# A change to a kernel

A Trainium2 kernel in raw Bass. Each change is traced through the code before it is run; then its result is given, and at the end why.

## The inputs

From the reference program:

~~~python
kernel_name = 'mk_adj_resnorm_d1_adj_1024_81715f'
_drawn_inputs = setup_inputs
def setup_inputs(seed: int = 0):
    np.random.seed(seed)
    _w = jnp.asarray
    def _rec_inputs():
        import jax
        import jax.numpy as jnp
        _gk = jax.random.key(seed)
        x = -0.0002422 + 1 * jax.random.normal(jax.random.fold_in(_gk, 1), (128, 64, 1024), jnp.float32)
        _a = jax.random.bernoulli(jax.random.fold_in(_gk, 2), 0.0625, (128, 64, 64))
        _a = jnp.logical_or(_a, jnp.swapaxes(_a, -1, -2))
        _a = jnp.logical_or(_a, jnp.eye(64, dtype=bool))
        adj = _a.astype(jnp.int32)
        return x, adj
    x, adj = _rec_inputs()
    def _L0_gnn_setup():
        import jax, jax.numpy as jnp
        import numpy as np
        IN_DIM = 1024
        OUT_DIM = 1024
        BATCH = 256
        NUM_OBJS = 100
        key = jax.random.key(seed)
        k1, k2, k3, k4, k5 = jax.random.split(key, 5)
        stdv = 1.0 / np.sqrt(OUT_DIM)
        feature = jax.random.normal(k1, (BATCH, NUM_OBJS, IN_DIM), dtype=jnp.float32)
        graph = jax.random.randint(k2, (BATCH, NUM_OBJS, NUM_OBJS), 0, 2, dtype=jnp.int32)
        weight = jax.random.uniform(k3, (IN_DIM, OUT_DIM), dtype=jnp.float32, minval=-stdv, maxval=stdv)
        wq = jax.random.uniform(k4, (IN_DIM, OUT_DIM), dtype=jnp.float32, minval=-stdv, maxval=stdv)
        wk = jax.random.uniform(k5, (IN_DIM, OUT_DIM), dtype=jnp.float32, minval=-stdv, maxval=stdv)
        return {'feature': feature, 'graph': graph, 'weight': weight, 'wq': wq, 'wk': wk}
    _L0_gnn_all = _L0_gnn_setup()
    _L0_gnn_in = {k: v for k, v in _L0_gnn_all.items() if k in ('weight', 'wq', 'wk', )}
    del _L0_gnn_all
    return {
        "x": x,
        "adj": adj,
        "L0_gnn_weight": _L0_gnn_in["weight"],
        "L0_gnn_wq": _L0_gnn_in["wq"],
        "L0_gnn_wk": _L0_gnn_in["wk"],
    }
def setup_inputs(seed=0):
    import zlib
    import numpy as np
    out = dict(_drawn_inputs(seed))
    spreads = {}
    factors = {}
    for name, (base, spread) in spreads.items():
        noise = np.random.default_rng([zlib.crc32(name.encode()), seed]).standard_normal(out[name].shape)
        drawn = base * np.exp(spread * noise) if base else spread * noise
        out[name] = jnp.asarray(drawn.astype(out[name].dtype))
    for name, factor in factors.items():
        out[name] = (out[name] * factor).astype(out[name].dtype)
    return out
~~~

## The kernel

This version passes the check below. Parts that the changes do not touch are left out, as marked.

~~~python
import concourse.bass as bass
from concourse import mybir
from contextlib import ExitStack
P = 128
D = 1024
NODES = 64
SGS = 8
ROWS = 8192
TILES = 4
GROUPS = ROWS // (TILES * P)
C = D // P
H = 512
HALF = 4
PAIRS = SGS * TILES
EPS = 1e-5
BYTES = 4
KIB = 1024
B11, B21, B22, B12 = range(4)
P1, P2, P6, P7, P4, P5, P3 = range(7)
ORDER = [P1, P2, P6, P7, P5, P4, P3]
OP_B11, OP_B21, OP_T2, OP_T3, OP_T1, OP_T4, OP_B22 = range(7)
C11, C21, C12, C22 = range(4)
def graph_attention_resnorm(nc: bass.Bass, x, x_t, adj_t, w_v, wq_t, wk_t, out):
# ... lines 24 to 26 left out
    ALU = mybir.AluOpType
    ACT = mybir.ActivationFunctionType
    X = mybir.AxisListType.X
    ctx = ExitStack()
    with ctx:
        base = (nc.sbuf_base + 31) // 32 * 32
        def place(name, shape, dtype, at):
            size = BYTES
            for n in shape[1:]:
                size *= n
            assert base + at + size <= nc.sbuf_usable_end, name
            return nc.alloc_sbuf_tensor_at(name, shape, dtype, offset=base + at)
        mc = [place(f"mc{k}", [P, 2, HALF, H], f32r, 16 * KIB * k) for k in range(7)]
        mc_raw = [place(f"mc_raw{k}", [P, 2, HALF, H], f32, 16 * KIB * k) for k in range(7)]
        w_land = place("w_land", [P, 16, H], f32, 0)
        wq0 = place("wq0", [P, 2, C, H], f32r, 32 * KIB)
        wk_front = place("wk_front", [P, 6, 2, D], f32r, 64 * KIB)
# ... lines 44 to 51 left out
        op_raw = place("op_raw", [P, 2, 2, TILES, H], f32, 144 * KIB)
        y1 = place("y1", [P, HALF, H], f32, 176 * KIB)
        y2 = place("y2", [P, HALF, H], f32, 184 * KIB)
        y3 = place("y3", [P, HALF, H], f32, 192 * KIB)
        y4 = place("y4", [P, HALF, H], f32, 210 * KIB)
        t2_raw = place("t2_raw", [P, TILES, H], f32, 200 * KIB)
        adj_int = place("adj_int", [P, 8, NODES], i32, 208 * KIB)
        edge = place("edge", [P, 8, NODES], f32, 208 * KIB)
        score = place("score", [P, 8, NODES], f32, 208 * KIB)
        wv_s2 = place("wv_s2", [P, HALF, H], f32, 200 * KIB)
        xp = place("xp", [P, 2, 4, H], f32, 112 * KIB)
        tp = place("tp", [P, 4, H], f32, 128 * KIB)
        us = [place("u0", [P, 3, H], f32, 136 * KIB), place("u1", [P, 3, H], f32, 186 * KIB)]
        vop = place("vop", [P, 7, 2, H], f32r, 144 * KIB)
        rows = [place("rows0", [P, 2, D], f32, 176 * KIB), place("rows1", [P, 2, D], f32, 200 * KIB)]
        v21 = place("v21", [P, H], f32, 184 * KIB)
        at = place("at", [P, 2, 2, NODES], f32, 212 * KIB)
        small = 218 * KIB
        peak = place("peak", [P, 8], f32, small)
        total = place("total", [P, 8], f32, small + 32)
        inv_total = place("inv_total", [P, 8], f32, small + 64)
        stats = place("stats", [P, 2, 2, 2, 6], f32, small + 96)
        mean_var = place("mean_var", [P, 2, 2, 2], f32, small + 288)
        var_eps = place("var_eps", [P, 2, 2], f32, small + 320)
        rstd = place("rstd", [P, 2, 2], f32, small + 352)
        shift = place("shift", [P, 2, 2], f32, small + 384)
        minus_half = place("minus_half", [P, 1], f32, small + 416)
        psum = ctx.enter_context(nc.psum_tensor("psum", [P, 8, H], f32))
        score_sum = psum[:, 7, :].rearrange("p (t n) -> p t n", t=8)
        attn_d = nc.dram_tensor("attn_d", (SGS, P, 8, NODES), f32, kind="Internal").ap()
        GRAPHS = [slice(0, NODES), slice(NODES, 2 * NODES)]
        ALL = 4 * 7 * SGS
        def sem(name):
            return ctx.enter_context(nc.semaphore(name))
        def wait(eng, semaphore, count):
            if count > 0:
                eng.wait_ge(semaphore, count)
        w_landed = [sem(f"w_landed{n}") for n in range(16)]
        w_hi_split, w_lo_split = sem("w_hi_split"), sem("w_lo_split")
        m_done, m_copied, wq1_front_read = sem("m_done"), sem("m_copied"), sem("wq1_front_read")
# ... lines 92 to 94 left out
        op_hi, op_ready, prod_done = sem("op_hi"), sem("op_ready"), sem("prod_done")
        t2_half, t2_done, t_added = sem("t2_half"), sem("t2_done"), sem("t_added")
        p1_copied, u2_copied, u3_copied = sem("p1_copied"), sem("u2_copied"), sem("u3_copied")
        c11_ready, c21_ready, c22_ready, c12_ready = sem("c11_ready"), sem("c21_ready"), sem("c22_ready"), sem("c12_ready")
        scored, scores_read = sem("scored"), sem("scores_read")
        adj_loaded, edge_ready, softmax_step = sem("adj_loaded"), sem("edge_ready"), sem("softmax_step")
        shifted, exp_done, weighted = sem("shifted"), sem("exp_done"), sem("weighted")
        attn_stored = sem("attn_stored")
        wv_landed = sem("wv_landed")
        wv_s1t, wv_s2_made, wv_s3, wv_s1, wv_s4 = sem("wv_s1t"), sem("wv_s2_made"), sem("wv_s3"), sem("wv_s1"), sem("wv_s4")
        wv_hi, wv_lo = sem("wv_hi"), sem("wv_lo")
        xp_landed = [sem(f"xp_landed{n}") for n in range(2)]
        tp_made, vop_hi, vop_ready, pair_done = sem("tp_made"), sem("vop_hi"), sem("vop_ready"), sem("pair_done")
        p1s_copied, u2s_copied, u3s_copied = sem("p1s_copied"), sem("u2s_copied"), sem("u3s_copied")
        v_c11, v_c22, v_c12 = sem("v_c11"), sem("v_c22"), sem("v_c12")
        v_c21 = sem("v_c21")
        attended = [sem(f"attended{b}") for b in range(4)]
        added = [sem(f"added{b}") for b in range(4)]
        half_set = sem("half_set")
        at_loaded = [sem(f"at_loaded{n}") for n in range(2)]
        rows_loaded = [[sem(f"rows_loaded{n}_{a}") for a in range(2)] for n in range(2)]
        rows_stored = [[sem(f"rows_stored{n}_{a}") for a in range(2)] for n in range(2)]
        stats_done, aggregated, var_ready = sem("stats_done"), sem("aggregated"), sem("var_ready")
        rstd_ready, shift_ready, normed = sem("rstd_ready"), sem("shift_ready"), sem("normed")
        half_normed = sem("half_normed")
        def scored_first(s):
            return 2 * s + 1
        def scored_all(s):
            return 2 * s + (3 if s == SGS - 1 else 2)
        def slot(s, k):
            return (7 * s + k) % 2
        def pieces(s, k):
            return 4 * (7 * s + k)
        def products(s, k, o):
            return 4 * (7 * s + k) + o + 1
        def slot_free(eng, s, k):
            n = 7 * s + k
            if n >= 2:
                eng.wait_ge(prod_done, 4 * (n - 1))
        MC_HI_AT = {P1: 1, P7: 2, P2: 3, P4: 4, P6: 5, P5: 6, P3: 7}
        MC_AT = {P1: 1, P7: 2, P2: 3, P6: 4, P4: 5, P5: 6, P3: 7}
        WV_AT = {P6: 1, P7: 2, P4: 3, P1: 4, P5: 5, P2: 6, P3: 7}
        W_PARTS = []
# ... lines 138 to 145 left out
        TP_AT = {OP_T3: 0, OP_T2: 1, OP_T1: 2, OP_T4: 3}
        def pair_source(j, i):
            if i in TP_AT:
                return tp[:, TP_AT[i], :]
            return xp[:, j % 2, {OP_B11: B11, OP_B21: B21, OP_B22: B22}[i], :]
        def row_tile(j, a):
            return 2 * (j // TILES) + a, j % TILES
        block = ctx.enter_context(nc.Block())
        @block.sync
        def _(sp):
            def land(s, b):
                for t in range(TILES):
                    sp.dma_start(xr[:, b, t, :], x_block(s, t, b)).then_inc(x_landed[b][t], 16)
            def x_block(s, t, b):
                part, group = {B11: (0, 0), B21: (1, 0), B22: (1, 1), B12: (0, 1)}[b]
                return x_t[2 * s + group, t, part].rearrange("p c r -> p (c r)")
            def load_adj(s):
                for group in range(2):
                    sp.dma_start(adj_int[:, 4 * group:4 * group + 4, :], adj_t[2 * s + group]).then_inc(adj_loaded, 16)
            def load_wv(dst, part, h):
                sp.dma_start(dst, w_v[h, 4 * part:4 * part + 4].rearrange("c p n -> p c n")).then_inc(wv_landed, 16)
            for n, (_, _, source) in enumerate(W_PARTS):
                wait(sp, w_lo_split, n - 15)
                sp.dma_start(w_land[:, n % 16, :], source).then_inc(w_landed[n % 16], 16)
            land(0, B11)
# ... lines 171 to 175 left out
            def store_attn(s):
                sp.wait_ge(weighted, s + 1)
                sp.dma_start(attn_d[s], score[:, :, :]).then_inc(attn_stored, 16)
# ... lines 179 to 199 left out
            def load_xp(j):
                for b in range(4):
                    block = x_block(j // TILES, j % TILES, b)
                    if b in (B11, B21):
                        sp.dma_start(xp[:, j % 2, b, :], block).then_inc(xp_landed[j % 2], 16)
                    else:
                        there = xp[:, j % 2, b, :].rearrange("p (c r) -> p c r", c=HALF)
                        block = block.rearrange("p (c r) -> p c r", c=HALF)
                        for g in range(2):
                            sp.dma_start(there[:, :, GRAPHS[g]], block[:, :, GRAPHS[1 - g]])\
                              .then_inc(xp_landed[j % 2], 16)
            def load_rows(j):
                for a in range(2):
                    g, t = row_tile(j, a)
                    sp.dma_start(rows[j % 2][:, a, :], x[g, t]).then_inc(rows_loaded[j % 2][a], 16)
            def store_rows(j, a):
                g, t = row_tile(j, a)
                sp.wait_ge(normed, 2 * j + a + 1)
                sp.dma_start(out[g, t], rows[j % 2][:, a, :]).then_inc(rows_stored[j % 2][a], 16)
            def load_at(j):
                s, t = j // TILES, j % TILES
                sp.dma_start(at[:, j % 2, 0, :], attn_d[s, :, t, :]).then_inc(at_loaded[j % 2], 16)
                for g in range(2):
                    sp.dma_start(at[GRAPHS[g], j % 2, 1, :], attn_d[s, GRAPHS[1 - g], t + 4, :])\
                      .then_inc(at_loaded[j % 2], 16)
            s = SGS - 1
            sp.wait_ge(attn_stored, 16)
            sp.wait_ge(scored, scored_first(s))
            sp.wait_ge(t_added, 12 * s + 12)
            load_xp(0)
# ... lines 230 to 232 left out
            for j in range(PAIRS):
# ... lines 234 to 241 left out
                else:
                    store_rows(j - 1, 0)
                    store_rows(j - 1, 1)
                    if j + 1 < PAIRS:
                        for a in range(2):
                            sp.wait_ge(rows_stored[(j - 1) % 2][a], 16 * ((j - 1) // 2 + 1))
                        load_rows(j + 1)
                        sp.wait_ge(attended[C21], j)
                        sp.wait_ge(attended[C12], j)
                        if j + 1 == 7 * TILES:
                            sp.wait_ge(attn_stored, 16 * SGS)
# ... lines 253 to 260 left out
            for n in range(2):
                for a in range(2):
                    sp.wait_ge(rows_stored[n][a], 16 * PAIRS // 2 + (16 if n == a == 1 else 0))
        @block.tensor
        def _(pe):
            def passes(dst, left, right, first, last, chain=False):
                nc.tensor.matmul(dst, left[0], right[0], start=first, stop=False, skip_group_check=chain)
                nc.tensor.matmul(dst, left[0], right[1], start=False, stop=False, skip_group_check=chain)
                return nc.tensor.matmul(dst, left[1], right[0], start=False, stop=last, skip_group_check=chain)
            def m_passes(k, d, left):
                wk, e = (wk_front, d) if d < 6 else (wk_back, d - 6)
                o = slice(k // 4 * H, k // 4 * H + H)
                return passes(psum[:, k, :], left, (wk[:, e, 0, o], wk[:, e, 1, o]), d == 0, d == C - 1)
            for d in range(C):
                for k in range(8):
                    if k % 4 == 0:
                        pe.wait_ge(w_lo_split, 3 * d + 2 + k // 4)
                    q = slice(k % 4 * P, k % 4 * P + P)
                    last = m_passes(k, d, (wq0[:, 0, d, q], wq0[:, 1, d, q]))
                    if d == C - 1:
                        last.then_inc(m_done, 1)
            for d in range(C):
                pe.wait_ge(w_lo_split, 3 * C + d + 1)
                for k in range(8):
                    if d == 0:
                        pe.wait_ge(m_copied, k + 1)
                    q = slice(k % 4 * P, k % 4 * P + P)
                    last = m_passes(k, d, (wq1[:, d, 0, q], wq1[:, d, 1, q]))
                    if d == C - 1:
                        last.then_inc(m_done, 1)
                if d == 3:
                    last.then_inc(wq1_front_read, 1)
            def product(s, k, o, dst, first):
                sl = slot(s, k)
                q = slice(o * P, o * P + P)
                for c in range(HALF):
                    r = slice(c * P, c * P + P)
                    last = passes(dst, (mc[k][:, 0, c, q], mc[k][:, 1, c, q]),
                                  (op[:, sl, 0, :, r], op[:, sl, 1, :, r]), first and c == 0, c == HALF - 1, chain=k != P2)
                last.then_inc(prod_done, 1)
            def score_block(b, y, first, last):
                t0 = 4 if b in (B12, B22) else 0
                for o in range(HALF):
                    for t in range(TILES):
                        for g in GRAPHS:
                            r = slice(t * P + g.start, t * P + g.stop)
                            done = nc.tensor.matmul(score_sum[g, t0 + t, :], xr[:, b, t, o * P + g.start:o * P + g.stop],
                                                    y[:, o, r], start=(first and o == 0 and t == 0),
                                                    stop=(last and o == HALF - 1 and t == TILES - 1),
                                                    skip_group_check=True)
                return done
            def attend(j, b):
                a = b // 2
                u = us[j % 2]
                pe.wait_ge(at_loaded[j % 2], 48 * (j // 2 + 1))
                pe.wait_ge({C11: v_c11, C21: v_c21, C12: v_c12, C22: v_c22}[b], j + 1)
                wait(pe, added[b], j)
                v = {C11: u[:, 0, :], C21: v21[:, :], C12: u[:, 1, :], C22: u[:, 2, :]}[b]
                for g in range(2):
                    last = nc.tensor.matmul(psum[GRAPHS[1 - g if a else g], 4 + b, :], at[GRAPHS[g], j % 2, a, :],
                                            v[GRAPHS[g], :], start=True, stop=True)
                last.then_inc(attended[b], 1)
            for s in range(SGS):
                def ready(k):
                    pe.wait_ge(op_ready, pieces(s, k) + 4)
                    if s == 0:
                        pe.wait_ge(mc_lo, MC_AT[k])
                ready(P1)
                for o in range(4):
                    if s == 0:
                        pe.wait_ge(m_copied, 9 + o)
                    else:
                        pe.wait_ge(c12_ready, 4 * s - 3 + o)
                    product(s, P1, o, psum[:, o, :], True)
                    if o == 0 and s > 0:
                        pe.wait_ge(c22_ready, 4 * s)
                        pe.wait_ge(c12_ready, 4 * s)
                        score_block(B22, y3, False, False)
                        score_block(B12, y2, False, True).then_inc(scored, 1)
                ready(P2)
                for o in range(4):
# ... lines 342 to 362 left out
                for o in range(4):
                    pe.wait_ge(c21_ready, 4 * s + o + 1)
                    product(s, P5, o, psum[:, o, :], True)
                    if o == 0:
                        pe.wait_ge(c11_ready, 4 * s + 4)
                        pe.wait_ge(c21_ready, 4 * s + 4)
                        wait(pe, scores_read, s)
                        score_block(B11, y1, True, False)
                        score_block(B21, y4, False, False).then_inc(scored, 1)
                ready(P3)
                for o in range(4):
                    pe.wait_ge(c22_ready, 4 * s + o + 1)
                    product(s, P3, o, psum[:, o, :], False)
                    if o == 0 and s == SGS - 1:
                        pe.wait_ge(c22_ready, 4 * s + 4)
                        score_block(B22, y3, False, False).then_inc(scored, 1)
            def pair_product(j, i, dst, first):
                k = ORDER[i]
                pe.wait_ge(vop_ready, 7 * j + i + 1)
                if j == 0:
                    pe.wait_ge(wv_lo, WV_AT[k])
                for c in range(HALF):
                    r = slice(c * P, c * P + P)
                    last = passes(dst, (vop[:, i, 0, r], vop[:, i, 1, r]), (mc[k][:, 0, c, :], mc[k][:, 1, c, :]),
                                  first and c == 0, c == HALF - 1, chain=k != P2)
                last.then_inc(pair_done, 1)
            for j in range(PAIRS):
                chain = psum[:, j % 2, :]
                if j < 2:
                    pe.wait_ge(c12_ready, 4 * SGS - 3 + j)
                else:
                    pe.wait_ge(v_c21, j - 1)
                pair_product(j, 0, chain, True)
                if j == 0:
                    pe.wait_ge(c12_ready, 4 * SGS)
                    score_block(B12, y2, False, True).then_inc(scored, 1)
                else:
                    pe.wait_ge(v_c11, j)
                pair_product(j, 1, psum[:, 2, :], True)
                pe.wait_ge(p1s_copied, j + 1)
                pair_product(j, 2, chain, False)
                if j > 0:
                    if j == 1:
                        pe.wait_ge(scores_read, SGS)
                    attend(j - 1, C11)
                    attend(j - 1, C22)
                    attend(j - 1, C21)
                    attend(j - 1, C12)
                pe.wait_ge(u2s_copied, j + 1)
                pair_product(j, 3, chain, False)
                wait(pe, v_c12, j)
                pair_product(j, 4, psum[:, 3, :], True)
                pe.wait_ge(u3s_copied, j + 1)
                pair_product(j, 5, chain, False)
# ... lines 417 to 424 left out
        def _(act):
            def copy(dst, src):
                return nc.scalar.activation(dst, src, ACT.Copy)
            for n, (hi, _, _) in enumerate(W_PARTS):
                act.wait_ge(w_landed[n % 16], 16 * (n // 16 + 1))
                copy(hi, w_land[:, n % 16, :]).then_inc(w_hi_split, 1)
            def split_hi(k, raw):
                return copy(mc[k][:, 0, :, :], raw)
            for n in range(8):
                act.wait_ge(m_done, n + 1)
                copy((m_a21 if n >= 4 else m_a11)[:, n % 4, :], psum[:, n, :]).then_inc(m_copied, 1)
            act.wait_ge(w_lo_split, 4 * C)
            act.wait_ge(m_copied, 8)
            split_hi(P1, m_a11[:, :, :]).then_inc(mc_hi, 1)
            act.wait_ge(m_s3, 1)
            split_hi(P7, mc_raw[P7][:, 1, :, :]).then_inc(mc_hi, 1)
            def operand_hi(s, k, t, src):
                copy(op[:, slot(s, k), 0, t, :], src).then_inc(op_hi, 1)
            def block_hi(s, k, b):
                for t in range(TILES):
                    act.wait_ge(x_landed[b][t], 16 * (s + 1))
                    if t == 0:
                        if s == 0 and k == P1:
                            act.wait_ge(wq1_front_read, 1)
                        elif s == 0 and k == P2:
                            act.wait_ge(m_done, 16)
                        else:
                            slot_free(act, s, k)
                    operand_hi(s, k, t, xr[:, b, t, :])
            def sum_hi(s, k, n):
                for t in range(TILES):
                    act.wait_ge(t_added, 12 * s + 4 * n + t + 1)
                    operand_hi(s, k, t, op_raw[:, slot(s, k), 1, t, :])
            block_hi(0, P1, B11)
            for n in range(8, 16):
                act.wait_ge(m_done, n + 1)
                copy((m_a22 if n >= 12 else m_a12)[:, n % 4, :], psum[:, n % 8, :]).then_inc(m_copied, 1)
            act.wait_ge(m_copied, 16)
            split_hi(P2, m_a12[:, :, :]).then_inc(mc_hi, 1)
# ... lines 464 to 467 left out
            for s in range(SGS):
# ... lines 469 to 471 left out
                for o in range(4):
                    act.wait_ge(prod_done, products(s, P1, o))
                    copy(y1[:, o, :], psum[:, o, :]).then_inc(p1_copied, 1)
                slot_free(act, s, P6)
# ... lines 476 to 482 left out
                if s == 0:
                    split_hi(P5, mc_raw[P5][:, 1, :, :]).then_inc(mc_hi, 1)
                    split_hi(P3, mc_raw[P3][:, 1, :, :]).then_inc(mc_hi, 1)
                for o in range(4):
                    act.wait_ge(prod_done, products(s, P6, o))
                    if s == 0 and o == 0:
                        act.wait_ge(mc_lo, MC_AT[P4])
                    copy(y2[:, o, :], psum[:, o, :]).then_inc(u2_copied, 1)
                sum_hi(s, P4, 1)
                for o in range(4):
                    act.wait_ge(prod_done, products(s, P7, o))
                    copy(y3[:, o, :], psum[:, o, :]).then_inc(u3_copied, 1)
                sum_hi(s, P5, 2)
# ... lines 496 to 498 left out
                for o in range(4):
                    act.wait_ge(prod_done, products(s, P4, o))
                    copy(y4[:, o, :], psum[:, o, :]).then_inc(c21_ready, 1)
                block_hi(s, P3, B22)
                if not last:
                    block_hi(s + 1, P1, B11)
                else:
                    act.wait_ge(wv_s3, 1)
                    split_hi(P7, mc_raw[P7][:, 1, :, :]).then_inc(wv_hi, 1)
                    split_hi(P4, mc_raw[1][:, 0, :, :]).then_inc(wv_hi, 1)
            def pair_hi(j, i):
                act.wait_ge(xp_landed[j % 2], 96 * (j // 2 + 1))
                if j == 0:
                    act.wait_ge(prod_done, products(SGS - 1, P5, 3) if i < 4 else ALL)
                else:
                    act.wait_ge(pair_done, 7 * (j - 1) + i + 1)
                if i in (OP_T2, OP_T1, OP_T3, OP_T4):
                    act.wait_ge(tp_made, 4 * j + TP_AT[i] + 1)
                copy(vop[:, i, 0, :], pair_source(j, i)).then_inc(vop_hi, 1)
            def normalise(j, a):
                act.wait_ge(shift_ready, 2 * j + a + 1)
                r = rows[j % 2][:, a, :]
                nc.scalar.activation(r, r, ACT.Identity, bias=shift[:, j % 2, a:a + 1],
                                     scale=rstd[:, j % 2, a:a + 1]).then_inc(normed, 1)
            def softmax_exp():
                act.wait_ge(shifted, SGS)
                nc.scalar.activation(score[:, :, :], score[:, :, :], ACT.Exp).then_inc(exp_done, 1)
            act.wait_ge(wv_s1, 1)
            split_hi(P1, mc_raw[0][:, 1, :, :]).then_inc(wv_hi, 1)
            act.wait_ge(prod_done, products(SGS - 1, P5, 3))
            split_hi(P5, mc_raw[1][:, 0, :, :]).then_inc(wv_hi, 1)
            pair_hi(0, OP_B11)
            pair_hi(0, OP_B21)
            act.wait_ge(wv_lo, WV_AT[P5])
            split_hi(P2, mc_raw[1][:, 1, :, :]).then_inc(wv_hi, 1)
            pair_hi(0, OP_T2)
            pair_hi(0, OP_T3)
            pair_hi(0, OP_T1)
            pair_hi(0, OP_T4)
            for j in range(PAIRS + 1):
                more = j + 1 < PAIRS
                here = j < PAIRS
                u = us[j % 2]
                if here:
                    pair_hi(j, OP_B22)
                    act.wait_ge(pair_done, 7 * j + 1)
                    if j == 0:
                        act.wait_ge(scored, scored_all(SGS - 1))
                    else:
                        wait(act, attended[C11], j - 1)
                    copy(u[:, 0, :], psum[:, j % 2, :]).then_inc(p1s_copied, 1)
                if more:
                    pair_hi(j + 1, OP_B11)
                    pair_hi(j + 1, OP_B21)
                if here:
                    if j == 0:
                        act.wait_ge(prod_done, ALL)
                        act.wait_ge(wv_s4, 1)
                        split_hi(P3, wv_s2[:, :, :]).then_inc(wv_hi, 1)
                        softmax_exp()
                if here:
                    act.wait_ge(pair_done, 7 * j + 3)
                    wait(act, attended[C12], j - 1)
                    copy(u[:, 1, :], psum[:, j % 2, :]).then_inc(u2s_copied, 1)
                if more:
                    pair_hi(j + 1, OP_T2)
                if here:
                    act.wait_ge(pair_done, 7 * j + 4)
                    wait(act, attended[C22], j - 1)
                    copy(u[:, 2, :], psum[:, j % 2, :]).then_inc(u3s_copied, 1)
                if more:
                    pair_hi(j + 1, OP_T3)
                if j > 0:
                    normalise(j - 1, 0)
                if more:
                    pair_hi(j + 1, OP_T1)
                if 0 < j < PAIRS:
                    normalise(j - 1, 1)
                elif j == PAIRS:
                    act.wait_ge(shift_ready, 2 * PAIRS)
                    r = rows[1][:, 1, H:]
                    nc.scalar.activation(r, r, ACT.Identity, bias=shift[:, 1, 1:2], scale=rstd[:, 1, 1:2])\
                        .then_inc(normed, 1)
                if here:
                    act.wait_ge(pair_done, 7 * j + 6)
                    wait(act, attended[C21], j)
                    copy(v21[:, :], psum[:, j % 2, :]).then_inc(v_c21, 1)
                if more:
                    pair_hi(j + 1, OP_T4)
        @block.vector
        def _(dve):
            def low(dst, src, hi):
                return nc.vector.tensor_tensor(dst, src, hi.bitcast(f32), ALU.subtract)
            def add(dst, a, b):
                return nc.vector.tensor_tensor(dst, a, b, ALU.add)
            def sub(dst, a, b):
                return nc.vector.tensor_tensor(dst, a, b, ALU.subtract)
            for n, (hi, lo, _) in enumerate(W_PARTS):
                dve.wait_ge(w_hi_split, n + 1)
                low(lo, w_land[:, n % 16, :], hi).then_inc(w_lo_split, 1)
            def split_lo(k, raw):
                return low(mc[k][:, 1, :, :], raw, mc[k][:, 0, :, :])
            def m_lo(k, raw):
                dve.wait_ge(mc_hi, MC_HI_AT[k])
                split_lo(k, raw).then_inc(mc_lo, 1)
            def wv_lo_of(k, raw):
                dve.wait_ge(wv_hi, WV_AT[k])
                split_lo(k, raw).then_inc(wv_lo, 1)
            def operand_lo(s, k, t, raw):
                dve.wait_ge(op_hi, pieces(s, k) + t + 1)
                low(op[:, slot(s, k), 1, t, :], raw, op[:, slot(s, k), 0, t, :]).then_inc(op_ready, 1)
            def block_lo(s, k, b):
                for t in range(TILES):
                    operand_lo(s, k, t, xr[:, b, t, :])
            def sum_lo(s, k):
                for t in range(TILES):
                    operand_lo(s, k, t, op_raw[:, slot(s, k), 1, t, :])
# ... lines 616 to 618 left out
            dve.wait_ge(m_copied, 16)
            add(mc_raw[P5][:, 1, :, :], m_a21[:, :, :], m_a22[:, :, :]).then_inc(m_s1, 1)
            m_lo(P2, m_a12[:, :, :])
            block_lo(0, P2, B21)
            dve.wait_ge(m_s1, 1)
            dve.wait_ge(mc_lo, MC_AT[P7])
            sub(m_a11[:, :, :], mc_raw[P5][:, 1, :, :], m_a11[:, :, :]).then_inc(m_s2, 1)
            dve.wait_ge(m_s2, 1)
            sub(mc_raw[P3][:, 1, :, :], m_a12[:, :, :], m_a11[:, :, :]).then_inc(m_s4, 1)
            def wide(column):
                return column.unsqueeze(2).to_broadcast([P, 8, NODES])
            def step(n):
                dve.wait_ge(softmax_step, n)
            def softmax_shift(s):
                dve.wait_ge(adj_loaded, 32 * (s + 1))
                nc.vector.tensor_scalar(edge[:, :, :], adj_int[:, :, :], 0.0, None, ALU.not_equal)\
                    .then_inc(edge_ready, 1)
                dve.wait_ge(scored, scored_all(s))
                dve.wait_ge(edge_ready, s + 1)
                wait(dve, attn_stored, 16 * s)
                nc.vector.scalar_tensor_tensor(score[:, :, :].rearrange("p t n -> p (t n)"),
                                               psum[:, 7, :], 0.0, edge[:, :, :].rearrange("p t n -> p (t n)"),
                                               ALU.max, ALU.mult).then_inc(scores_read, 1)
                dve.wait_ge(scores_read, s + 1)
                nc.vector.reduce_max(peak[:, :], score[:, :, :], X).then_inc(softmax_step, 1)
                step(3 * s + 1)
                sub(score[:, :, :], score[:, :, :], wide(peak[:, :])).then_inc(shifted, 1)
            def softmax_weights(s):
                dve.wait_ge(exp_done, s + 1)
                nc.vector.reduce_sum(total[:, :], score[:, :, :], X).then_inc(softmax_step, 1)
                step(3 * s + 2)
                nc.vector.reciprocal(inv_total[:, :], total[:, :]).then_inc(softmax_step, 1)
                step(3 * s + 3)
                nc.vector.tensor_tensor(score[:, :, :], score[:, :, :], wide(inv_total[:, :]), ALU.mult)\
                    .then_inc(weighted, 1)
            for s in range(SGS):
                last = s == SGS - 1
                if s > 0:
                    block_lo(s, P2, B21)
                    softmax_shift(s - 1)
                wait(dve, t_added, 12 * (s - 1) + 8)
                for t in range(TILES):
                    dve.wait_ge(x_landed[B22][t], 16 * (s + 1))
                    dve.wait_ge(x_landed[B12][t], 16 * (s + 1))
                    if s == 0:
                        dve.wait_ge(mc_lo, MC_AT[P2])
                        dve.wait_ge(m_s4, 1)
                    sub(t2_raw[:, t, :], xr[:, B22, t, :], xr[:, B12, t, :]).then_inc(t2_half, 1)
                for t in range(TILES):
                    dve.wait_ge(t2_half, 4 * s + t + 1)
                    add(t2_raw[:, t, :], t2_raw[:, t, :], xr[:, B11, t, :]).then_inc(t2_done, 1)
                def first_block(o):
                    dve.wait_ge(prod_done, products(s, P2, o))
                    dve.wait_ge(p1_copied, 4 * s + o + 1)
                    add(y1[:, o, :], psum[:, 4 + o % 3, :], y1[:, o, :]).then_inc(c11_ready, 1)
                if s == 0:
                    first_block(0)
# ... lines 676 to 689 left out
                if last:
                    dve.wait_ge(wv_landed, 64)
                    dve.wait_ge(prod_done, products(s, P6, 3))
                    add(mc_raw[P6][:, 1, :, :], mc_raw[0][:, 0, :, :], mc_raw[1][:, 0, :, :]).then_inc(wv_s1t, 1)
                    dve.wait_ge(wv_s1t, 1)
                    dve.wait_ge(t_added, 12 * s + 8)
                    sub(wv_s2[:, :, :], mc_raw[P6][:, 1, :, :], mc_raw[0][:, 1, :, :]).then_inc(wv_s2_made, 1)
                sum_lo(s, P5)
                if last:
                    wv_lo_of(P6, wv_s2[:, :, :])
                block_lo(s, P3, B22)
                if last:
                    wv_lo_of(P7, mc_raw[P7][:, 1, :, :])
                    wv_lo_of(P4, mc_raw[1][:, 0, :, :])
                for o in range(4):
                    dve.wait_ge(prod_done, products(s, P5, o))
                    dve.wait_ge(u3_copied, 4 * s + o + 1)
                    add(y3[:, o, :], psum[:, o, :], y3[:, o, :]).then_inc(c22_ready, 1)
                if not last:
                    block_lo(s + 1, P1, B11)
                    for o in range(4):
                        dve.wait_ge(prod_done, products(s, P3, o))
                        add(y2[:, o, :], psum[:, o, :], y2[:, o, :]).then_inc(c12_ready, 1)
            def pair_lo(j, i):
                dve.wait_ge(vop_hi, 7 * j + i + 1)
                low(vop[:, i, 1, :], pair_source(j, i), vop[:, i, 0, :]).then_inc(vop_ready, 1)
            def c12_last(o):
                dve.wait_ge(prod_done, products(SGS - 1, P3, o))
                add(y2[:, o, :], psum[:, o, :], y2[:, o, :]).then_inc(c12_ready, 1)
            wv_lo_of(P1, mc_raw[0][:, 1, :, :])
            wv_lo_of(P5, mc_raw[1][:, 0, :, :])
            c12_last(0)
            pair_lo(0, OP_B11)
            pair_lo(0, OP_B21)
            c12_last(1)
            dve.wait_ge(wv_s4, 1)
            wv_lo_of(P2, mc_raw[1][:, 1, :, :])
            pair_lo(0, OP_T2)
            pair_lo(0, OP_T3)
            c12_last(2)
            c12_last(3)
            pair_lo(0, OP_T1)
            pair_lo(0, OP_T4)
            def residual(j, b):
                a, h = b // 2, b % 2
                r = rows[j % 2][:, a, h * H:(h + 1) * H]
                dve.wait_ge(rows_loaded[j % 2][a], 16 * (j // 2 + 1))
                dve.wait_ge(attended[b], j + 1)
                add(r, psum[:, 4 + b, :], r).then_inc(added[b], 1)
                dve.wait_ge(added[b], j + 1)
                nc.vector.bn_stats(stats[:, j % 2, a, h, :], r).then_inc(stats_done, 1)
            def variance(j, a, count):
                dve.wait_ge(stats_done, count)
                nc.vector.bn_aggr(mean_var[:, j % 2, a, :], stats[:, j % 2, a, :, :].rearrange("p h s -> p (h s)"))\
                    .then_inc(aggregated, 1)
                dve.wait_ge(aggregated, 2 * j + a + 1)
                nc.vector.tensor_scalar(var_eps[:, j % 2, a:a + 1], mean_var[:, j % 2, a, 1:2], EPS, None, ALU.add)\
                    .then_inc(var_ready, 1)
            def shift_rows(j, a):
                dve.wait_ge(rstd_ready, 2 * j + a + 1)
                nc.vector.scalar_tensor_tensor(shift[:, j % 2, a:a + 1], mean_var[:, j % 2, a, 0:1], -1.0,
                                               rstd[:, j % 2, a:a + 1], ALU.mult, ALU.mult).then_inc(shift_ready, 1)
            for j in range(PAIRS + 1):
                more = j + 1 < PAIRS
                here = j < PAIRS
                if j > 0:
                    u = us[(j - 1) % 2]
                    dve.wait_ge(pair_done, 7 * j)
                    add(u[:, 1, :], psum[:, 3, :], u[:, 1, :]).then_inc(v_c12, 1)
                u = us[j % 2]
                if here:
                    pair_lo(j, OP_B22)
                if more:
                    pair_lo(j + 1, OP_B11)
                if j == 0:
                    softmax_shift(SGS - 1)
                if here:
                    dve.wait_ge(pair_done, 7 * j + 2)
                    dve.wait_ge(p1s_copied, j + 1)
                    add(u[:, 0, :], psum[:, 2, :], u[:, 0, :]).then_inc(v_c11, 1)
                if more:
                    pair_lo(j + 1, OP_B21)
                if j == 0:
                    wv_lo_of(P3, wv_s2[:, :, :])
                    softmax_weights(SGS - 1)
                if 0 < j < PAIRS:
                    residual(j - 1, C11)
                if more:
                    pair_lo(j + 1, OP_T2)
                if 0 < j < PAIRS:
                    residual(j - 1, C22)
                if j > 0:
                    residual(j - 1, C21)
                    variance(j - 1, 0, 4 * j - 1)
                    residual(j - 1, C12)
                    shift_rows(j - 1, 0)
                    variance(j - 1, 1, 4 * j)
                if more:
                    pair_lo(j + 1, OP_T3)
                if here:
                    dve.wait_ge(pair_done, 7 * j + 5)
                    dve.wait_ge(u3s_copied, j + 1)
                    add(u[:, 2, :], psum[:, 3, :], u[:, 2, :]).then_inc(v_c22, 1)
                if j > 0:
                    shift_rows(j - 1, 1)
                if more:
                    pair_lo(j + 1, OP_T1)
                    pair_lo(j + 1, OP_T4)
                if j == PAIRS - 1:
                    residual(j, C11)
                    residual(j, C22)
                if j == PAIRS:
                    r = rows[1][:, 1, :H]
                    nc.vector.tensor_scalar(r, r, mean_var[:, 1, 1, 0:1], rstd[:, 1, 1:2], ALU.subtract, ALU.mult)\
                        .then_inc(half_normed, 1)
        @block.gpsimd
        def _(pool):
            def add(dst, a, b):
                return nc.gpsimd.tensor_tensor(dst, a, b, ALU.add)
            def sub(dst, a, b):
                return nc.gpsimd.tensor_tensor(dst, a, b, ALU.subtract)
            nc.gpsimd.memset(minus_half[:, :], -0.5).then_inc(half_set, 1)
            pool.wait_ge(half_set, 1)
            pool.wait_ge(w_lo_split, 4 * C)
            pool.wait_ge(m_copied, 8)
            sub(mc_raw[P7][:, 1, :, :], m_a11[:, :, :], m_a21[:, :, :]).then_inc(m_s3, 1)
            def raw(s, k, t):
                return op_raw[:, slot(s, k), 1, t, :]
            for s in range(SGS):
                last = s == SGS - 1
                slot_free(pool, s, P7)
                for t in range(TILES):
                    pool.wait_ge(x_landed[B12][t], 16 * (s + 1))
                    sub(raw(s, P7, t), xr[:, B22, t, :], xr[:, B12, t, :]).then_inc(t_added, 1)
                slot_free(pool, s, P4)
                for t in range(TILES):
                    pool.wait_ge(t2_done, 4 * s + t + 1)
                    sub(raw(s, P4, t), xr[:, B21, t, :], t2_raw[:, t, :]).then_inc(t_added, 1)
                slot_free(pool, s, P5)
                for t in range(TILES):
                    sub(raw(s, P5, t), xr[:, B12, t, :], xr[:, B11, t, :]).then_inc(t_added, 1)
                if last:
                    pool.wait_ge(wv_landed, 64)
                    pool.wait_ge(prod_done, products(s, P7, 3))
                    sub(mc_raw[P7][:, 1, :, :], mc_raw[0][:, 1, :, :], mc_raw[0][:, 0, :, :])\
                        .then_inc(wv_s3, 1)
                    pool.wait_ge(wv_lo, WV_AT[P4])
                    add(mc_raw[1][:, 0, :, :], mc_raw[0][:, 0, :, :], mc_raw[1][:, 0, :, :])\
                        .then_inc(wv_s1, 1)
                    sub(wv_s2[:, :, :], mc_raw[1][:, 1, :, :], wv_s2[:, :, :]).then_inc(wv_s4, 1)
            def pair_sums(j):
                pool.wait_ge(xp_landed[j % 2], 96 * (j // 2 + 1))
                b = [xp[:, j % 2, n, :] for n in range(4)]
                if j == 0:
                    pool.wait_ge(scored, scored_all(SGS - 1) - 1)
                else:
                    pool.wait_ge(vop_ready, 7 * (j - 1) + OP_T4 + 1)
                sub(tp[:, 0, :], b[B22], b[B12]).then_inc(tp_made, 1)
                pool.wait_ge(tp_made, 4 * j + 1)
                add(tp[:, 1, :], tp[:, 0, :], b[B11]).then_inc(tp_made, 1)
                sub(tp[:, 2, :], b[B12], b[B11]).then_inc(tp_made, 1)
                pool.wait_ge(tp_made, 4 * j + 2)
                sub(tp[:, 3, :], b[B21], tp[:, 1, :]).then_inc(tp_made, 1)
            def root(j, a):
                pool.wait_ge(var_ready, 2 * j + a + 1)
                nc.gpsimd.tensor_tensor(rstd[:, j % 2, a:a + 1], var_eps[:, j % 2, a:a + 1], minus_half[:, :], ALU.pow)\
                    .then_inc(rstd_ready, 1)
# ... lines 857 to 863 left out
def kernel(x, adj, L0_gnn_weight, L0_gnn_wq, L0_gnn_wk):
# ... lines 865 to 879 left out
    for name, a in (("x", x), ("x_t", x_t), ("adj_t", adj_t), ("w_v", w_v), ("wq_t", wq_t), ("wk_t", wk_t)):
        a = np.ascontiguousarray(a)
        arrays[name] = a
        args.append(nc.dram_tensor(name, a.shape, mybir.dt.from_np(a.dtype), kind="ExternalInput").ap())
    out = nc.dram_tensor("out", (GROUPS, TILES, P, D), mybir.dt.float32, kind="ExternalOutput").ap()
# ... lines 885 to 888 left out
~~~

## The check

Each version is built for the chip and then run in the instruction-level simulator with its race detector on. The run must end, and the outputs must be finite and agree with the reference within bounds. A version can fail by a data race, a semaphore race, a deadlock, NaN or inf, wrong values, a read of memory that it has not written, or a refusal by the build. The simulator fills memory that was never written with NaN and refuses most reads of bytes that still belong to an earlier tile.

## Change 1, to the kernel above

~~~diff
--- before.py
+++ after.py
@@ -61,7 +61,7 @@
         wv_s2 = place("wv_s2", [P, HALF, H], f32, 200 * KIB)
         xp = place("xp", [P, 2, 4, H], f32, 112 * KIB)
         tp = place("tp", [P, 4, H], f32, 128 * KIB)
-        us = [place("u0", [P, 3, H], f32, 136 * KIB), place("u1", [P, 3, H], f32, 186 * KIB)]
+        us = [place("u0", [P, 3, H], f32, 192 * KIB), place("u1", [P, 3, H], f32, 186 * KIB)]
         vop = place("vop", [P, 7, 2, H], f32r, 144 * KIB)
         rows = [place("rows0", [P, 2, D], f32, 176 * KIB), place("rows1", [P, 2, D], f32, 200 * KIB)]
         v21 = place("v21", [P, H], f32, 184 * KIB)
@@ -76,6 +76,7 @@
         rstd = place("rstd", [P, 2, 2], f32, small + 352)
         shift = place("shift", [P, 2, 2], f32, small + 384)
         minus_half = place("minus_half", [P, 1], f32, small + 416)
+        idle = place("idle", [P, 2 * P], f32, 206 * KIB)
         psum = ctx.enter_context(nc.psum_tensor("psum", [P, 8, H], f32))
         score_sum = psum[:, 7, :].rearrange("p (t n) -> p t n", t=8)
         attn_d = nc.dram_tensor("attn_d", (SGS, P, 8, NODES), f32, kind="Internal").ap()
@@ -110,7 +111,7 @@
         v_c21 = sem("v_c21")
         attended = [sem(f"attended{b}") for b in range(4)]
         added = [sem(f"added{b}") for b in range(4)]
-        half_set = sem("half_set")
+        half_set, idle_set = sem("half_set"), sem("idle_set")
         at_loaded = [sem(f"at_loaded{n}") for n in range(2)]
         rows_loaded = [[sem(f"rows_loaded{n}_{a}") for a in range(2)] for n in range(2)]
         rows_stored = [[sem(f"rows_stored{n}_{a}") for a in range(2)] for n in range(2)]
@@ -271,8 +272,23 @@
                 wk, e = (wk_front, d) if d < 6 else (wk_back, d - 6)
                 o = slice(k // 4 * H, k // 4 * H + H)
                 return passes(psum[:, k, :], left, (wk[:, e, 0, o], wk[:, e, 1, o]), d == 0, d == C - 1)
+            pe.wait_ge(idle_set, 1)
+            for n in range(4):
+                nc.tensor.matmul(psum[:, 7, :2 * P], idle[:, :P], idle[:, :], start=True, stop=True)
+            first_four = [(k, psum[:, k, :], slice(k * P, k * P + P)) for k in range(4)]
+            pe.wait_ge(w_hi_split, 2)
+            for k, dst, q in first_four:
+                nc.tensor.matmul(dst, wq0[:, 0, 0, q], wk_front[:, 0, 0, :H], start=True, stop=False)
+            pe.wait_ge(w_lo_split, 1)
+            for k, dst, q in first_four:
+                nc.tensor.matmul(dst, wq0[:, 1, 0, q], wk_front[:, 0, 0, :H], start=False, stop=False)
+            pe.wait_ge(w_lo_split, 2)
+            for k, dst, q in first_four:
+                nc.tensor.matmul(dst, wq0[:, 0, 0, q], wk_front[:, 0, 1, :H], start=False, stop=False)
             for d in range(C):
                 for k in range(8):
+                    if d == 0 and k < 4:
+                        continue
                     if k % 4 == 0:
                         pe.wait_ge(w_lo_split, 3 * d + 2 + k // 4)
                     q = slice(k % 4 * P, k % 4 * P + P)
@@ -394,14 +410,16 @@
                     pe.wait_ge(v_c21, j - 1)
                 pair_product(j, 0, chain, True)
                 if j == 0:
-                    pe.wait_ge(c12_ready, 4 * SGS)
-                    score_block(B12, y2, False, True).then_inc(scored, 1)
+                    pe.wait_ge(c12_ready, 4 * SGS - 1)
                 else:
                     pe.wait_ge(v_c11, j)
                 pair_product(j, 1, psum[:, 2, :], True)
                 pe.wait_ge(p1s_copied, j + 1)
                 pair_product(j, 2, chain, False)
-                if j > 0:
+                if j == 0:
+                    pe.wait_ge(c12_ready, 4 * SGS)
+                    score_block(B12, y2, False, True).then_inc(scored, 1)
+                else:
                     if j == 1:
                         pe.wait_ge(scores_read, SGS)
                     attend(j - 1, C11)
@@ -525,9 +543,8 @@
                 nc.scalar.activation(score[:, :, :], score[:, :, :], ACT.Exp).then_inc(exp_done, 1)
             act.wait_ge(wv_s1, 1)
             split_hi(P1, mc_raw[0][:, 1, :, :]).then_inc(wv_hi, 1)
-            act.wait_ge(prod_done, products(SGS - 1, P5, 3))
+            pair_hi(0, OP_B11)
             split_hi(P5, mc_raw[1][:, 0, :, :]).then_inc(wv_hi, 1)
-            pair_hi(0, OP_B11)
             pair_hi(0, OP_B21)
             act.wait_ge(wv_lo, WV_AT[P5])
             split_hi(P2, mc_raw[1][:, 1, :, :]).then_inc(wv_hi, 1)
@@ -542,10 +559,7 @@
                 if here:
                     pair_hi(j, OP_B22)
                     act.wait_ge(pair_done, 7 * j + 1)
-                    if j == 0:
-                        act.wait_ge(scored, scored_all(SGS - 1))
-                    else:
-                        wait(act, attended[C11], j - 1)
+                    wait(act, attended[C11], j - 1)
                     copy(u[:, 0, :], psum[:, j % 2, :]).then_inc(p1s_copied, 1)
                 if more:
                     pair_hi(j + 1, OP_B11)
@@ -555,7 +569,6 @@
                         act.wait_ge(prod_done, ALL)
                         act.wait_ge(wv_s4, 1)
                         split_hi(P3, wv_s2[:, :, :]).then_inc(wv_hi, 1)
-                        softmax_exp()
                 if here:
                     act.wait_ge(pair_done, 7 * j + 3)
                     wait(act, attended[C12], j - 1)
@@ -568,6 +581,8 @@
                     copy(u[:, 2, :], psum[:, j % 2, :]).then_inc(u3s_copied, 1)
                 if more:
                     pair_hi(j + 1, OP_T3)
+                if j == 0:
+                    softmax_exp()
                 if j > 0:
                     normalise(j - 1, 0)
                 if more:
@@ -705,6 +720,8 @@
                     dve.wait_ge(prod_done, products(s, P5, o))
                     dve.wait_ge(u3_copied, 4 * s + o + 1)
                     add(y3[:, o, :], psum[:, o, :], y3[:, o, :]).then_inc(c22_ready, 1)
+                if last:
+                    add(mc_raw[1][:, 0, :, :], mc_raw[0][:, 0, :, :], mc_raw[1][:, 0, :, :]).then_inc(wv_s1, 1)
                 if not last:
                     block_lo(s + 1, P1, B11)
                     for o in range(4):
@@ -717,9 +734,9 @@
                 dve.wait_ge(prod_done, products(SGS - 1, P3, o))
                 add(y2[:, o, :], psum[:, o, :], y2[:, o, :]).then_inc(c12_ready, 1)
             wv_lo_of(P1, mc_raw[0][:, 1, :, :])
+            pair_lo(0, OP_B11)
+            c12_last(0)
             wv_lo_of(P5, mc_raw[1][:, 0, :, :])
-            c12_last(0)
-            pair_lo(0, OP_B11)
             pair_lo(0, OP_B21)
             c12_last(1)
             dve.wait_ge(wv_s4, 1)
@@ -761,8 +778,6 @@
                     pair_lo(j, OP_B22)
                 if more:
                     pair_lo(j + 1, OP_B11)
-                if j == 0:
-                    softmax_shift(SGS - 1)
                 if here:
                     dve.wait_ge(pair_done, 7 * j + 2)
                     dve.wait_ge(p1s_copied, j + 1)
@@ -771,7 +786,7 @@
                     pair_lo(j + 1, OP_B21)
                 if j == 0:
                     wv_lo_of(P3, wv_s2[:, :, :])
-                    softmax_weights(SGS - 1)
+                    softmax_shift(SGS - 1)
                 if 0 < j < PAIRS:
                     residual(j - 1, C11)
                 if more:
@@ -794,6 +809,9 @@
                     shift_rows(j - 1, 1)
                 if more:
                     pair_lo(j + 1, OP_T1)
+                if j == 0:
+                    softmax_weights(SGS - 1)
+                if more:
                     pair_lo(j + 1, OP_T4)
                 if j == PAIRS - 1:
                     residual(j, C11)
@@ -808,6 +826,7 @@
                 return nc.gpsimd.tensor_tensor(dst, a, b, ALU.add)
             def sub(dst, a, b):
                 return nc.gpsimd.tensor_tensor(dst, a, b, ALU.subtract)
+            nc.gpsimd.memset(idle[:, :], 0.0).then_inc(idle_set, 1)
             nc.gpsimd.memset(minus_half[:, :], -0.5).then_inc(half_set, 1)
             pool.wait_ge(half_set, 1)
             pool.wait_ge(w_lo_split, 4 * C)
@@ -831,11 +850,10 @@
                 if last:
                     pool.wait_ge(wv_landed, 64)
                     pool.wait_ge(prod_done, products(s, P7, 3))
+                    pool.wait_ge(op_ready, pieces(s, P5) + 4)
                     sub(mc_raw[P7][:, 1, :, :], mc_raw[0][:, 1, :, :], mc_raw[0][:, 0, :, :])\
                         .then_inc(wv_s3, 1)
                     pool.wait_ge(wv_lo, WV_AT[P4])
-                    add(mc_raw[1][:, 0, :, :], mc_raw[0][:, 0, :, :], mc_raw[1][:, 0, :, :])\
-                        .then_inc(wv_s1, 1)
                     sub(wv_s2[:, :, :], mc_raw[1][:, 1, :, :], wv_s2[:, :, :]).then_inc(wv_s4, 1)
             def pair_sums(j):
                 pool.wait_ge(xp_landed[j % 2], 96 * (j // 2 + 1))
~~~

### Trace

1. The hunks in order.
   - `u0` moves from 136 KiB to 192 KiB.
   - New `idle` at 206 KiB, with semaphore `idle_set`.
   - PE start: four idle matmuls into bank 7; the d=0, k<4 products are taken apart over banks 0-3.
   - PE pair 0: `c12_ready` wait of 31, and `score_block(B12)` moved behind the third pair product.
   - ACT: `pair_hi(0, OP_B11)` before the P5 split; the `scored_all` wait is removed; `softmax_exp` moved later.
   - DVE: `wv_s1` add taken over from Pool; the `pair_lo`/`c12_last` order changed; `softmax_shift` and `softmax_weights` moved later.
   - Pool: `idle` memset, a new `op_ready` wait, and the add removed.

2. Does `u0` hit live data? It is 3·512·4 = 6 KiB, so 192-198 KiB, inside `y3` (192-200). It misses `u1` (186-192), `rows1` (200-208) and `v21` (184-186). The last `y3` reader is PE's `score_block(B22, y3, ...)` at s=7, in P3 after o=0. ACT's first `u0` write waits for `pair_done` ≥ 1, from a later matmul. The Trainium skill's TensorE page says matmuls complete in program order, so the reads are over. The DVE writes of `y3` precede `c22_ready` 32, which PE waited for.

3. Who else depended on the removed `scored_all` wait (17)? The late score block reads `y2` (184-192) and xr B12. `v21` is written after `pair_done` 6, `u1` after `pair_done` 8; both come from PE work behind the score block, which now sits before product 3. `tp` (128-136) is written by Pool at `scored` ≥ 16, as before. The base of xr is left out; with `u0` away from 136 KiB, no new write lands in it from these lines.

4. `idle` is 256·4 = 1 KiB, so 206-207 KiB. Pool writes it first and PE waits `idle_set` 1: initialised, f32 on both sides, PSUM output 256 columns in bank 7. Who overwrites those bytes? `t2_raw`, `wv_s2` and `rows1` all come far later, behind PE progress. The places of `wq1`, `wk_back` and `m_a*` are left out. The wait `wq1_front_read` before op slot 0 and `m_done` 16 before slot 1 tie `wq1` to the op buffers, and `m_s4` before `t2_raw` ties an `m_a` to 200 KiB. `m_a` copies wait for `m_done` ≥ 1, behind the idle matmuls. Nothing printed conflicts.

5. Banks 0-3 at d=0: `start=True` once per bank, then two `start=False` passes; at d=1 `m_passes` gives start False. Three passes, the same products as `passes`. Bank 7 holds idle zeros until d=0, k=7 restarts it with start True. The loop skips k=0..3 only for d=0; k=4 still waits for `w_lo_split` 2+1=3. `w_lo_split` 1 must mean `wq0[:, 1, 0]`; the order in `W_PARTS` is left out, so this stays unconfirmed. The old waits of 2 and 3 agree with wq0 and a wk half being parts 0 and 1.

6. Pair 0 banks: product 0 writes bank 0 after `c12_ready` 29 (o=0 read). Product 1 writes bank 2 and needs o=2 read: 28+3 = 31, exactly the new wait. Product 4 writes bank 3 and needs 32, waited by the score block earlier. Product 2 continues bank 0 after `p1s_copied` 1. Closed by the counts.

7. Is the DVE `wv_s1` add safe? It overwrites `mc_raw[1][:, 0]`. Readers: ACT's P4 split (`wv_hi` 3, waited in `wv_lo_of(P4)`), DVE's own P4 lo and `wv_s1t`, and no Pool read. Inputs landed: DVE waited `wv_landed` 64. ACT's P1 split then overwrites `mc_raw[0][:, 0]`, which Pool's S3 reads; ACT waited `wv_s3` before its P7 split. DVE's P1 lo overwrites `mc_raw[0][:, 1]`, also read by S3; `wv_hi` covers that. S1 values: `mc_raw[0][:, 0]` is still raw at the add, since ACT's P1 split needs `wv_s1`. `wv_lo_of(P5)` reads the sum after `wv_hi` 5, which ACT gives after `wv_s1`.

8. Pool's remaining S4 subtract waits `wv_lo` 3, hence P6 lo of `wv_s2` is done. DVE's P2 lo overwrites `mc_raw[1][:, 1]` only after `wv_s4`. The new Pool wait `op_ready` ≥ pieces(7,P5)+4 = 4·54+4 = 220 needs DVE `sum_lo(P5)`, fed by ACT `sum_hi` and `t_added` 96, all issued earlier; neither waits for `wv_s3` first. No cycle.

9. ACT/DVE order after the loop. ACT: P1 hi, vop B11, P5 hi, vop B21, wait `wv_lo` 5, P2 hi. DVE: P1 lo, B11, c12(0), P5 lo, B21, c12(1), P2 lo. Each DVE wait precedes the matching ACT wait. `pair_hi` for i=0 still waits `products(7, P5, 3)`, so P5's mc and slot 0 (144-160) are free. `xp_landed` 96 depends on `scored` 15 and `t_added` 96, both already met. Is `xp` free? `load_xp` is unchanged.

10. Pair 0, softmax cycle test. DVE after `v_c11` and pair_lo(1,B21): P3 lo, then `softmax_shift(7)` waits `scored` 17. PE reaches the score block with `p1s_copied` 1, `vop_ready` 3 and `c12_ready` 32, all given before. ACT copies at `pair_done` 3 and 4, does T2 and T3 of pair 1 (Pool's `pair_sums(1)` needs `vop_ready` 6, met before the loop), then exp waits `shifted` 8. DVE does T2, T3, waits `pair_done` 5 and `u3s_copied` 1, adds, then T1: `vop_hi` 12 comes after exp, which needs only the finished shift. `softmax_weights` gets `exp_done` 8, then T4: `vop_hi` 13 after ACT's `v21` copy at `pair_done` 6, `vop_ready` 6 being old. It drains.

11. Bank 7: PE's attend(0, C22) at j=1 waits `scores_read` 8, given by the moved shift in j=0. Step counts 22, 23, 24 keep their order. `store_attn(7)` fires later; its place on sync is left out, but the old weights already needed pair 1's xp, and the moved ones need no further DMA. The wait of 16·8 before group 7's `at` load still guards the store.

12. Middle and last trips: for j=1 and j=31 the PE branch `else` equals the old `j > 0`; `wait(act, attended[C11], j - 1)` is a no-op at j=0 and 1, as formerly at 1. At j=31 `if more` drops T1 and T4 together, as before.

13. No fault follows from the printed lines. The riskiest new access is `u0` over `y3` without the score wait, closed by `act.wait_ge(pair_done, 7 * j + 1)` and PE completion order. The residual doubt is the unseen `W_PARTS` order and the places of the early buffers. The forecast is a pass.

Verdict before the run: it passes the check (chance of passing: 84 in 100).

### Result

The version passed the check. It also gave the right result on a Trainium2 chip.

## Why change 1 passed

A near version failed with a data race:

~~~text
RaceCondition: Single-core race (core 0)
WRITE(adj_int_80) without proper synchronization with prior op READ(idle_102) which is PE instruction #4, but this WRITE is only synchronized with PE instructions through #0. The current op is SDMA packets on HWDGE queue of SP (qSPDynamicHW) engines 0,1,2,3,4,5,6,7,8,9,10,11,12,13,14,15 (#41 on engine 0).
Prior Instruction I-997 :  PE Matmult out=[dt.float32@psum_set+3584:[[4096, 128], [1, 256]]] in=[dt.float32@idle_102_set:[[256, 128], [1, 256]], dt.float32@idle_102_set:[[256, 128], [1, 128]]] start_tensor_calc=True stop_tensor_calc=True tile_size=(128, 128) tile_position=(0, 0) 
[cut]
~~~

From that version to this one:

~~~diff
--- before.py
+++ after.py
@@ -77,5 +77,5 @@
         shift = place("shift", [P, 2, 2], f32, small + 384)
         minus_half = place("minus_half", [P, 1], f32, small + 416)
-        idle = place("idle", [P, 2 * P], f32, 209 * KIB)
+        idle = place("idle", [P, 2 * P], f32, 206 * KIB)
         psum = ctx.enter_context(nc.psum_tensor("psum", [P, 8, H], f32))
         score_sum = psum[:, 7, :].rearrange("p (t n) -> p t n", t=8)
~~~

The easiest place to break is the address of `idle`, which is [P, 256] f32, or 1 KiB. At 206 KiB it fills 206-207. `adj_int`, `edge` and `score` start at 208 KiB and take 8·64·4 = 2 KiB, so they miss it.

In the near version `idle` sat at 209-210, inside `adj_int`. The message names the pair: an SP-queue DMA writing `adj_int_80` against a PE matmul reading `idle_102`, PE instruction #4, while the DMA was ordered only through PE #0. The calls of `load_adj` are left out, but the message shows that the load does not wait for the idle matmuls.

Among the buffers whose places are printed, the bytes at 206 KiB are shared with `t2_raw[:, 3, :]` (206-208), `wv_s2` and `rows1`. The first writer of these is the DVE `sub(t2_raw[:, t, :], ...)`. It comes after `dve.wait_ge(m_copied, 16)`, and those ACT copies wait for `m_done`, which later matmuls raise. The Trainium skill's TensorE page says matmuls complete in program order, so the idle reads are over. That a DMA must be ordered behind a prior reader is the message's rule.

The other risky move, `u0` over `y3`, is held by `act.wait_ge(pair_done, 7 * j + 1)`: that matmul is issued after the `y3` score block.

The trace in hindsight. Step 4 decided it: it placed `idle` at 206-207 KiB and put the printed overwriters behind PE progress. It did not mention `adj_int` at 208 KiB, the buffer that the near version hit, though its range already excludes it. Step 5 rested on the left-out `W_PARTS` order, and step 4 on the left-out places of the early buffers. The pass is consistent with both, and the correct chip result supports the weight order. Step 11 left the place of `store_attn(7)` open; the passing run shows no hang there.

To carry over. When a change adds a scratch buffer for warm-up matmuls, compute its byte range and check every buffer sharing those bytes, early DMA destinations above all, for a wait that puts its first write behind the matmuls' reads.
